# Delta-rule attention layer with two decayed states, plus a feed-forward branch

A Trainium2 kernel in raw Bass, and a series of changes to it. Each change is traced through the code, then its result is given.

The kernel first runs layer norms and a gated feed-forward network over 8 groups of 512 tokens, the last of which ends inside the attention, then attention over 64 blocks n, where `n % B` selects the sequence and `n // B` the group of heads. Every engine has its own instruction stream, and most run a pipelined `body(k)` that works on several blocks at once, from the projections of block `k + 3` to the output of block `k - 2`. The tensor engine projects k, q, two decay gates and v into the PSUM banks `PA0` and `PA1`, forms chunk products in `PR0` and `PR1`, and updates the states S and R through `SB` and `RB`. The scalar engine evaluates the exponentials and logarithms, the vector engine masks and scales, GpSimd builds the operands against the state and the small inverses, and DMAs rearrange blocks through DRAM. Explicit semaphores, most of them counted per block, order the handovers between engines and the reuse of buffers and banks across engines.

## The inputs

The reference program's inputs, by name, type and shape:

~~~text
L0_attn_x: float32 [16, 256, 128]
L0_attn_Wq: float32 [1024, 128]
L0_attn_Wk: float32 [1024, 128]
L0_attn_Wv: float32 [1024, 128]
L0_attn_Wa: float32 [1024, 128]
L0_attn_ba: float32 [1024]
L0_attn_Wb: float32 [16, 128]
L0_attn_bb: float32 [16]
L0_attn_Wg: float32 [16, 128]
L0_attn_bg: float32 [16]
L0_attn_WaR: float32 [1024, 128]
L0_attn_baR: float32 [1024]
L0_attn_Wo: float32 [128, 1024]
L0_attn_ln_w: float32 [128]
L0_attn_ln_b: float32 [128]
L0_ffn_w1_w: float32 [512, 128]
L0_ffn_w1_s: float32 [512]
L0_ffn_w2_w: float32 [512, 128]
L0_ffn_w2_s: float32 [512]
L0_ffn_h1_w: float32 [512, 512]
L0_ffn_h1_s: float32 [512]
L0_ffn_h2_w: float32 [512, 512]
L0_ffn_h2_s: float32 [512]
L0_ffn_w3_w: float32 [128, 512]
L0_ffn_w3_s: float32 [128]
~~~

## The kernel

This version passes the check below. Parts that the changes do not touch are left out, as marked.

~~~python
import math
from contextlib import ExitStack
import numpy as np
import concourse.bass as bass
from concourse import mybir
F32 = mybir.dt.float32
I32 = mybir.dt.int32
ALU = mybir.AluOpType
ACT = mybir.ActivationFunctionType
AX = mybir.AxisListType
P = 128
B, T, DM = 16, 256, 128
H, DH = 16, 64
DI = H * DH
HID = 512
NBLK = B * T // P
QD = H // 4
NQ = B * QD
LAST = NQ - 1
C = 64
NCH = T // C
SUB = 32
MID = SUB // 2 - 1
BASE = 16
NM = 2 * NCH * 2
RING = 4
EPS = 1e-5
NORM_SHIFT = 20
EXP_MAX = 180.0
RN_MAX = 1e12
LN_FLOOR = 1e-30
LN_EXP_SET = 6
FFN_TOK = 512
GROUPS = B * T // FFN_TOK
LANE_STEPS = 2 * (BASE - 1) + 1
OPS = 6
LANE_W = BASE * SUB
LANE_RUN = LANE_W - BASE
WCOLS = 5 * 256
KF_S, QF_S, KP_S, KF_R, QF_R = range(5)
M_ID, M_BD, M_TRI, M_Z0, M_Z1 = 0, 128, 256, 448, 480
NCONST = 512
LATE_COLS = 2 * 10 * (T - C) + 2 * T + 2 * 4 * (T - C) + 2 * NM * C + NM * SUB + 14 * P + 2 * T
SEMAPHORES = {
# ... lines 45 to 55 left out
    "zeroed": "GpSimd's zeros", "ready": "buffers of attention hold their zeros",
    "x_zeroed": "x_dram holds zeros",
    "w_loaded": "projection weights", "wo_loaded": "rows of Wo",
    "k_ps": "k in PSUM", "q_ps": "q in PSUM", "a_ps": "S's decay gate in PSUM", "n2_ps": "squared norms", "r_ps": "R's decay gate in PSUM",
    "v_ps": "v in PSUM, tokens on partitions", "k_sq": "squares of k", "q_sb": "q in SBUF", "ea_sb": "exp(-z) of S", "er_sb": "exp(-z) of R",
    "cl_s": "S's held in range", "cl_r": "R's held in range", "ls_sb": "log decays of S", "lr_sb": "log decays of R",
    "rn_ln": "their logarithms", "rn_sb": "one over the norms",
    "kn": "normed k", "cum": "running sums of log decays within a chunk (2)", "dm": "sums from the anchors",
    "dfar": "first halves' sums from the second anchor, and second anchor to chunk's end", "vt_sb": "v in SBUF",
    "e_rel": "decays from the anchor", "e_k": "decays to the anchor", "e_full": "decays from the chunk's begin, and of the chunk",
    "kdiag": "K^ of the own half", "kfar": "K^ of the first half for the second",
    "kk": "k's operands", "kp": "k's operands of the predictions", "qq": "q's operands", "kf": "k against the state", "ea1": "one over S's gate", "kfull": "operands against the state",
    "kend": "k decayed to the chunk's end", "k_out": "it is in DRAM", "k_in": "back with its halves of tokens on partitions (4 DMAs)", "kT": "turned",
# ... lines 69 to 80 left out
def constant_tiles():
    r = np.arange(P)[:, None]
    c = np.arange(P)[None, :]
    out = np.zeros((P, NCONST), np.float32)
    out[:, M_ID:M_ID + P] = r == c
    out[:, M_BD:M_BD + P] = (r // DH) == (c // DH)
    s, t = r % C, np.arange(C)[None, :]
    for kind, strict in enumerate((1, 0, 1)):
        out[:, M_TRI + kind * C:M_TRI + (kind + 1) * C] = s + strict <= t
    for i in range(2):
        out[:, M_Z0 + i * BASE:M_Z0 + (i + 1) * BASE] = (r // SUB % 2 == i) & (r % SUB < BASE)
    out[:, M_Z1:M_Z1 + SUB] = r % C < SUB
    return out
def delta_rule_layer(nc, x, win, woT, wbg_in, bbg_in, nb_in, lnw, lnb,
                     w1T, w2T, h1T, h2T, w3T, s1, s2, sh1, sh2, s3, consts, out):
    ctx = ExitStack()
    with ctx:
        def sb(name, cols, dt=F32, rows=P):
            return ctx.enter_context(nc.sbuf_tensor(name, [rows, cols], dt))
        bank = [ctx.enter_context(nc.psum_tensor(f"bank{i}", [P, 512], F32)) for i in range(8)]
        s = {name: ctx.enter_context(nc.semaphore(name)) for name in SEMAPHORES}
# ... lines 102 to 111 left out
        def v3(ap, a):
            return ap.rearrange("p (a c) -> p a c", a=a)
# ... lines 114 to 116 left out
        with ExitStack() as px:
            def sx(name, cols):
                return px.enter_context(nc.sbuf_tensor(name, [P, cols], F32))
            xa = sx("xa", B * T)
            xc = sx("xc", B * T)
            sq = sx("sq", B * T)
        def ring(name, n, cols):
            return [sb(f"{name}{i}", cols) for i in range(n)]
        AS = ring("AS", 3, NCH * 2 * 3 * C)
        AR = ring("AR", 3, NCH * 2 * 2 * C)
        rst = sb("rst", 2 * T)
        XF = sb("XF", NM * C)
        lane_x = sb("lane_x", LANE_W)
        lane_id = sb("lane_id", BASE * BASE)
        wts = ring("wt", 2, WCOLS)
        wo = sb("wo", 2 * DM)
        ea = sb("ea", 4 * T)
        with ExitStack() as pa:
            def sa(name, cols):
                return pa.enter_context(nc.sbuf_tensor(name, [P, cols], F32))
            hw1 = sa("hw1", 4 * HID)
# ... lines 138 to 151 left out
        with ExitStack() as pb:
            def sbb(name, cols, rows=P):
                return pb.enter_context(nc.sbuf_tensor(name, [rows, cols], F32))
# ... lines 155 to 170 left out
            KQF = ringb("KQF", 2, 10 * (T - C)) + KQF_late
# ... lines 172 to 190 left out
        k_dram = nc.dram_tensor("k_dram", (2, 4, SUB, 4 * (T - C)), F32).ap()
        n_dram = nc.dram_tensor("n_dram", (2, 4, NM, SUB, SUB), F32).ap()
        x_dram = nc.dram_tensor("x_dram", (2, 4, NM, SUB, SUB), F32).ap()
        PA0, PA1, PR0, PR1, IV, SB, RB, OB = bank
        hd = [slice(h * DH, (h + 1) * DH) for h in range(2)]
        def kqf(n, kind, p, c):
            o = (kind * 2 + p) * (T - C) + (c - 1) * C
            return KQF[n % RING][:, o:o + C]
        def prod(n, y, c, p, kind):
            o = ((c * 2 + p) * (3 - y) + kind) * C
            return (AS, AR)[y][n % 3][:, o:o + C]
# ... lines 202 to 204 left out
        def pc(t, p):
            return t[:, p * DH:(p + 1) * DH]
        def on(n):
            return 0 <= n <= LAST
        def need(eng, name, value):
            if value > 0:
                eng.wait_ge(s[name], value)
        @block.sync
        def _(sp):
# ... lines 214 to 227 left out
            sp.dma_start(wbg[:, :], wbg_in).then_inc(s["ld_small"], 16)
            for h in range(2):
                sp.dma_start(bbg[hd[h], :], bbg_in[h].partition_broadcast(DH)).then_inc(s["ld_small"], 16)
            sp.dma_start(nba[:, :], nb_in).then_inc(s["ld_small"], 16)
            sp.wait_ge(s["ready"], 1)
            sp.dma_start(x_dram.rearrange("r e m a b -> (r e m) (a b)"), XF[:, :]).then_inc(s["x_zeroed"], 16)
            def load_weights(g):
                need(sp, "v_ps", (g - 1) * B)
                sp.dma_start(wts[g % 2][:, :], win[g * P:(g + 1) * P, :]).then_inc(s["w_loaded"], 16)
            def load_wo(n):
                need(sp, "out_ps", n)
                sp.dma_start(v3(wo[:, :], 2), woT[(n // B) * 2 * P:(n // B + 1) * 2 * P, :].rearrange("(p r) m -> r p m", p=2)).then_inc(s["wo_loaded"], 16)
            def lanes_out(n):
                need(sp, "lane_step", (n + 1) * LANE_STEPS)
                need(sp, "x_in", (n - 1) * 4 * 16)
                if n == 0:
                    sp.wait_ge(s["x_zeroed"], 16)
                half_lanes = 4 * NM
                for j in range(2):
                    run = slice(j * (LANE_W + BASE), j * (LANE_W + BASE) + LANE_RUN)
                    sp.dma_start(x_dram[n % 2].rearrange("e m a b -> (e m) (a b)")[:, run],
                                 lane_x[j * half_lanes:(j + 1) * half_lanes, 0:LANE_RUN]).then_inc(s["x_out"], 16)
                need(sp, "x_out", (n + 1) * 2 * 16)
                need(sp, "nx0", n)
                need(sp, "zt", n)
                for e in range(4):
                    i = e % 2
                    sp.dma_start(v3(XF[e * SUB:(e + 1) * SUB, :], NM)[:, :, i * SUB:(i + 1) * SUB],
                                 x_dram[n % 2, e].rearrange("m a b -> a m b")).then_inc(s["x_in"], 16)
# ... lines 257 to 286 left out
                need(sp, "acc_add", n + 1)
                sp.dma_start(out[b * T:(b + 1) * T, :].rearrange("(n p) m -> p n m", p=P), v3(acc[:, b * T:(b + 1) * T], 2)).then_inc(s["stored"], 16)
            def body(k):
                b, l = on(k + 2), on(k + 1)
                if l:
                    lanes_out(k + 1)
                if on(k) and k % B == B // 2 and k // B + 1 < QD:
                    load_weights(k // B + 1)
                if on(k) and (k) % B == 0:
                    load_wo(k)
                if on(k - 2) and k - 2 >= (QD - 1) * B:
                    store(k - 2)
                if b:
                    blocks_out(k + 2, 0)
# ... lines 301 to 310 left out
        def _(pe):
# ... lines 312 to 320 left out
            def turn_xn(gr):
                pe.wait_ge(s["xn_ready"], 1 if gr == 0 else 2)
                turn(gr, xc, gr)
            def turn_xh(gr):
# ... lines 325 to 335 left out
            def first_layer(g):
# ... lines 337 to 339 left out
                for o in range(4):
# ... lines 341 to 344 left out
                    pe.matmul(bank[2 * (o % 2)][:, :], w1[:, o * P:(o + 1) * P], tok, start=True, stop=True)
                    pe.matmul(bank[2 * (o % 2) + 1][:, :], w2[:, o * P:(o + 1) * P], tok, start=True, stop=True).then_inc(s["up_ps"], 1)
            def second_layer(g):
                if g == 0:
# ... lines 349 to 408 left out
            pe.wait_ge(s["down_used"], GROUPS - 1)
            def late_second(o):
                for k in range(4):
                    ins = pe.matmul(bank[4 + o][:, :], hw1[:, k * HID + o * P:k * HID + (o + 1) * P], hA[:, k * FFN_TOK:(k + 1) * FFN_TOK], start=(k == 0), stop=(k == 3))
                ins.then_inc(s["g1_ps"], 1)
            def late_third(o):
                pe.wait_ge(s["g1_sb"], 4 * GROUPS)
                for k in range(4):
                    ins = pe.matmul(bank[4 + o][:, :], hw2[:, k * HID + o * P:k * HID + (o + 1) * P], hB[:, k * FFN_TOK:(k + 1) * FFN_TOK], start=(k == 0), stop=(k == 3))
                ins.then_inc(s["g2_ps"], 1)
            def late_last(tb):
                pe.wait_ge(s["g2_sb"], 4 * GROUPS)
                for k in range(4):
                    ins = pe.matmul(bank[6][:, tb * P:(tb + 1) * P], hA[:, k * FFN_TOK + tb * P:k * FFN_TOK + (tb + 1) * P], w3[:, k * DM:(k + 1) * DM], start=(k == 0), stop=(k == 3))
                if tb == 3:
                    ins.then_inc(s["down_ps"], 1)
            def xh(n):
                return xhT[:, (n % B) * T:(n % B + 1) * T]
            def wcol(n, kind, p):
                return wts[n // B % 2][:, kind * 256 + p * P:kind * 256 + (p + 1) * P]
            def project_kq(n):
                need(pe, "w_loaded", (n // B + 1) * 16)
                need(pe, "kn", n)
                need(pe, "vt_sb", n)
                for p in range(2):
                    ins = pe.matmul(PA0[:, p * T:(p + 1) * T], wcol(n, 1, p), xh(n), start=True, stop=True)
                ins.then_inc(s["k_ps"], 1)
                for p in range(2):
                    ins = pe.matmul(PA1[:, p * T:(p + 1) * T], wcol(n, 0, p), xh(n), start=True, stop=True)
                ins.then_inc(s["q_ps"], 1)
                if n == 0:
                    late_second(0)
                elif n == 1:
                    late_third(0)
            def project_a(n):
                need(pe, "q_sb", n + 1)
                for p in range(2):
                    ins = pe.matmul(PA1[:, p * T:(p + 1) * T], wcol(n, 2, p), xh(n), start=True, stop=True)
                ins.then_inc(s["a_ps"], 1)
                if n == 0:
                    late_second(1)
                elif n == 1:
                    late_third(1)
            def norms(n):
                need(pe, "k_sq", n + 1)
                need(pe, "er_sb", n + 1)
                pe.matmul(PA1[:, :], cst[:, M_BD:M_BD + P], ksq[:, :], start=True, stop=True).then_inc(s["n2_ps"], 1)
                if n == 0:
                    late_second(3)
                elif n == 1:
                    late_third(3)
            def project_r(n):
                need(pe, "ea_sb", n + 1)
                for p in range(2):
                    ins = pe.matmul(PA1[:, p * T:(p + 1) * T], wcol(n, 3, p), xh(n), start=True, stop=True)
                ins.then_inc(s["r_ps"], 1)
                if n == 0:
                    late_second(2)
                elif n == 1:
                    late_third(2)
            def project_v(n):
                need(pe, "rn_ln", n + 1)
                for c in range(NCH):
                    for h in range(2):
                        ins = pe.matmul(PA1[hd[h], c * P:(c + 1) * P], xh(n)[:, c * C:(c + 1) * C], wts[n // B % 2][:, 4 * 256 + h * P:4 * 256 + (h + 1) * P],
                                        start=True, stop=True)
                ins.then_inc(s["v_ps"], 1)
                if n == 1:
                    for tb in range(4):
                        late_last(tb)
            def products(n, g):
                y, chunks = (0, (g,)) if g < NCH else (1, (2 * (g - NCH), 2 * (g - NCH) + 1))
                kinds, kq_first = (3, 0) if y == 0 else (2, 3)
                dst = (PR0, PR1)[g % 2]
                need(pe, "kp", n + 1)
                need(pe, "qq", n + 1)
                need(pe, "kdiag", n + 1)
                need(pe, "kfar", n + 1)
                need(pe, "pr_sb", OPS * n + g - 1)
                for ci, c in enumerate(chunks):
                    for p in range(2):
                        m = (y * 2 + p) * NCH + c
                        o = (ci * 2 + p) * kinds * C
                        for i in range(2):
                            for h in range(2):
                                rhs = v3(kq[hd[h], :], 5)[:, kq_first:kq_first + kinds, p * T + c * C + i * SUB:p * T + c * C + (i + 1) * SUB]
# ... lines 495 to 520 left out
            def level1_nx(n):
                need(pe, "xc", n + 1)
                for y in range(2):
                    for c in range(NCH):
                        for p in range(2):
                            m = y * 2 * NCH + c * 2 + p
                            for h in range(2):
                                r, t = slice(h * C, h * C + SUB), slice(h * C + SUB, (h + 1) * C)
                                ins = pe.matmul(IV[t, m * SUB:(m + 1) * SUB], prod(n, y, c, p, 0)[r, SUB:C], Xc[r, m * SUB:(m + 1) * SUB],
                                                start=True, stop=True)
                ins.then_inc(s["nx1"], 1)
# ... lines 532 to 539 left out
            def s_w(n, c):
                need(pe, "ss_sb", 3 * n + c)
                need(pe, "r_sb", 4 * n + c)
                need(pe, "kfull", n + 1)
                for p in range(2):
                    for h in range(2):
                        ins = pe.matmul(pc(SB, p)[hd[h], :], kqf(n, KF_S, p, c)[hd[h], :], pc(Sst[c % 2], p)[hd[h], :], start=True, stop=True)
                ins.then_inc(s["sw_ps"], 1)
            def s_y(n, c):
                if c:
                    need(pe, "sw_sb", 3 * n + c)
                    w = wS[c % 2][:, :]
                else:
                    need(pe, "vt_sb", n + 1)
                    need(pe, "z1", n + 1)
                    need(pe, "r_sb", 4 * n)
                    w = vt[n % RING][:, 0:P]
                for p in range(2):
                    for h in range(2):
                        ins = pe.matmul(SB[hd[h], P + p * DH:P + (p + 1) * DH], zf(n, 0, c, p)[hd[h], :], pc(w, p)[hd[h], :], start=True, stop=True)
                ins.then_inc(s["sy_ps"], 1)
            def s_s(n, c):
                need(pe, "sy_sb", 4 * n + c + 1)
                need(pe, "kT", n + 1)
                for p in range(2):
                    for h in range(2):
                        o = (p * 3 + c) * C
                        ins = pe.matmul(SB[hd[h], 2 * P + p * DH:2 * P + (p + 1) * DH], kendT[n % 2][hd[h], o:o + C], pc(yS[c % 2], p)[hd[h], :],
                                        start=True, stop=True)
                ins.then_inc(s["ss_ps"], 1)
            def s_o(n, c):
                need(pe, "sy_sb", 4 * n + c + 1)
                if c == 0:
                    need(pe, "o_sb", n)
                for p in range(2):
                    for h in range(2):
                        o = OB[hd[h], c * P + p * C:c * P + (p + 1) * C]
                        pe.matmul(o, pc(yS[c % 2], p)[hd[h], :], prod(n, 0, c, p, 1)[hd[h], :], start=(c == 0 and p == 0), stop=False, skip_group_check=True)
                    if c:
                        for h in range(2):
                            o = OB[hd[h], c * P + p * C:c * P + (p + 1) * C]
                            pe.matmul(o, pc(Sst[c % 2], p)[hd[h], :], kqf(n, QF_S, p, c)[hd[h], :], start=False, stop=False, skip_group_check=True)
# ... lines 582 to 593 left out
            def r_w(n, c):
                need(pe, "rs_sb", 3 * n + c)
                need(pe, "ry_sb", 4 * n + c)
                need(pe, "kfull", n + 1)
                for p in range(2):
                    for h in range(2):
                        ins = pe.matmul(pc(RB, p)[hd[h], :], kqf(n, KF_R, p, c)[hd[h], :], pc(Rst[c % 2], p)[hd[h], :], start=True, stop=True)
                ins.then_inc(s["rw_ps"], 1)
# ... lines 602 to 613 left out
            def r_s(n, c):
                need(pe, "ry_sb", 4 * n + c + 1)
                need(pe, "kT", n + 1)
                for p in range(2):
                    for h in range(2):
                        o = (6 + p * 3 + c) * C
                        ins = pe.matmul(RB[hd[h], 2 * P + p * DH:2 * P + (p + 1) * DH], kendT[n % 2][hd[h], o:o + C], pc(yR[c % 2], p)[hd[h], :],
                                        start=True, stop=True)
                ins.then_inc(s["rs_ps"], 1)
            def r_o(n, c):
                need(pe, "ry_sb", 4 * n + c + 1)
                for p in range(2):
                    for h in range(2):
                        o = OB[hd[h], c * P + p * C:c * P + (p + 1) * C]
                        ins = pe.matmul(o, pc(yR[c % 2], p)[hd[h], :], prod(n, 1, c, p, 1)[hd[h], :], start=False, stop=(c == 0), skip_group_check=True)
                    if c:
                        for h in range(2):
                            o = OB[hd[h], c * P + p * C:c * P + (p + 1) * C]
                            ins = pe.matmul(o, pc(Rst[c % 2], p)[hd[h], :], kqf(n, QF_R, p, c)[hd[h], :], start=False, stop=True, skip_group_check=True)
                if c == 3:
                    ins.then_inc(s["o_ps"], 1)
            def project_out(n):
                need(pe, "o_sb", n + 1)
                need(pe, "wo_loaded", (n // B + 1) * 16)
                need(pe, "z1", min(n + 2, NQ))
                need(pe, "acc_add", n)
                for b in range(2):
                    for p in range(2):
                        ins = pe.matmul(IV[:, b * DM:(b + 1) * DM], oS[:, p * T + b * P:p * T + (b + 1) * P], wo[:, p * DM:(p + 1) * DM],
                                        start=(p == 0), stop=(p == 1))
                ins.then_inc(s["out_ps"], 1)
            def body(k):
# ... lines 646 to 655 left out
                if f:
                    r_w(k - 2, 3)
                if e:
                    s_y(k - 1, 0)
                if b:
                    norms(k + 2)
                if e:
                    s_s(k - 1, 0)
                if f:
                    r_y(k - 2, 3)
                if l:
                    products(k + 1, 1)
                if e:
# ... lines 669 to 682 left out
                if l:
                    products(k + 1, 4)
                if e:
                    s_o(k - 1, 0)
                    s_s(k - 1, 1)
                    r_s(k - 1, 0)
                if f:
                    project_out(k - 2)
                if e:
                    s_p(k - 1, 1)
                    r_w(k - 1, 1)
                if l:
                    products(k + 1, 5)
                if e:
                    r_o(k - 1, 0)
                    s_w(k - 1, 2)
                if b:
                    project_v(k + 2)
                if e:
                    s_y(k - 1, 2)
                    s_o(k - 1, 1)
                    r_y(k - 1, 1)
                    s_s(k - 1, 2)
                    s_o(k - 1, 2)
# ... lines 707 to 711 left out
                if d:
                    level0_nx(k)
                if e:
                    r_w(k - 1, 2)
                if a:
                    project_a(k + 3)
                if e:
                    s_w(k - 1, 3)
                if d:
                    level0_zd(k)
                if e:
                    r_y(k - 1, 2)
                    s_y(k - 1, 3)
                    r_o(k - 1, 1)
                if a:
                    project_r(k + 3)
                if d:
                    level1_nx(k)
            for k in range(-3, LAST + 3):
                body(k)
        @block.vector
        def _(dve):
# ... lines 734 to 738 left out
            def norm(i, src, cen, tmp, dst, lo, hi):
                def n3(t):
                    return t[:, lo * DM:hi * DM].rearrange("p (n m) -> p n m", n=hi - lo)
                def bc(col):
                    return col.unsqueeze(2).to_broadcast([P, hi - lo, DM])
                mean, var, std, rstd = (st[:, k * NBLK + lo:k * NBLK + hi] for k in range(4))
                link(dve.tensor_reduce(mean, n3(src), axis=AX.X, op=ALU.add))
                link(dve.tensor_scalar(mean, mean, 1.0 / DM, None, ALU.mult))
                link(dve.tensor_tensor(n3(cen), n3(src), bc(mean), ALU.subtract))
                link(dve.tensor_tensor(n3(tmp), n3(cen), n3(cen), ALU.mult))
                link(dve.tensor_reduce(var, n3(tmp), axis=AX.X, op=ALU.add))
                dve.tensor_scalar(var, var, 1.0 / DM, None, ALU.mult).then_inc(s["stat_ready"], 1)
                dve.wait_ge(s["rstd_sq"], i + 1)
                link(dve.reciprocal(rstd, std))
                dve.tensor_tensor(n3(dst), n3(cen), bc(rstd), ALU.mult).then_inc(s["xn_ready"], 1)
            def hidden(g):
                for o in range(4):
# ... lines 756 to 759 left out
                    dve.scalar_tensor_tensor(out=hA[:, o * FFN_TOK:(o + 1) * FFN_TOK], in0=bank[2 * (o % 2) + 1][:, :], scalar=sc[:, 4 + o:5 + o],
                                             in1=silu[:, o * FFN_TOK:(o + 1) * FFN_TOK], op0=ALU.mult, op1=ALU.mult).then_inc(s["h1_sb"], 1)
            def add_bias(half):
                dve.wait_ge(s["ld_small"], 16 * 6)
                dve.wait_ge(s["bg_ps"], half + 1)
                dve.tensor_tensor(v3(bsum[:, half * 512:(half + 1) * 512], 32), v3(bank[7][:, :], 32),
                                  bbg[:, :].unsqueeze(1).to_broadcast([P, 32, 4 * QD]), ALU.add).then_inc(s["bg_add"], 1)
            def add_ffn(g):
                dve.wait_ge(s["ld_w3"], 16 * 2)
                dve.wait_ge(s["down_ps"], g + 1)
                dve.tensor_tensor(v3(dn[:, :], 4), v3(bank[6][:, :], 4), s3b[:, :].unsqueeze(1).to_broadcast([P, 4, DM]), ALU.mult).then_inc(s["down_used"], 1)
                dve.wait_ge(s["down_used"], g + 1)
                dve.wait_ge(s["acc_init"], 1)
# ... lines 773 to 775 left out
            dve.memset(small[:, 1:2], 0.5 * NORM_SHIFT * math.log(2.0))
            dve.memset(small[:, 2:3], EPS).then_inc(s["consts_set"], 1)
            dve.wait_ge(s["ld_x0"], 16)
            norm(0, xa, xc, sq, xc, 0, 4)
            dve.wait_ge(s["ld_up"], 16 * 4)
            for g in range(GROUPS):
# ... lines 782 to 785 left out
                    dve.wait_ge(s["xn_ready"], 2)
                    dve.tensor_tensor(acc[:, :], xa[:, :], xc[:, :], ALU.add).then_inc(s["acc_init"], 1)
                elif g == 1:
                    dve.wait_ge(s["acc_init"], 1)
                    norm(2, xc, sq, xa, sq, 0, NBLK)
                    dve.wait_ge(s["ld_small"], 16 * 6)
                    dve.wait_ge(s["root_set"], 1)
                    dve.memset(small[:, 3:4], LN_FLOOR)
                    dve.tensor_scalar(nba[:, :], nba[:, :], -1.0, None, ALU.mult).then_inc(s["nba"], 1)
                elif g == 6:
                    add_bias(0)
                    add_bias(1)
                if g < GROUPS - 1:
                    add_ffn(g)
# ... lines 800 to 803 left out
            def clamp_s(n):
                need(dve, "ea_sb", n + 1)
                dve.tensor_scalar(ea[:, 0:2 * T], ea[:, 0:2 * T], EXP_MAX, None, ALU.min).then_inc(s["cl_s"], 1)
            def clamp_r(n):
                need(dve, "er_sb", n + 1)
                dve.tensor_scalar(ea[:, 2 * T:], ea[:, 2 * T:], EXP_MAX, None, ALU.min).then_inc(s["cl_r"], 1)
            def norm_k(n):
                need(dve, "rn_sb", n + 1)
                need(dve, "kfull", n)
                need(dve, "kfar", n)
                dve.scalar_tensor_tensor(out=kn[:, :], in0=n2[:, :], scalar=RN_MAX, in1=PA0[:, :], op0=ALU.min, op1=ALU.mult).then_inc(s["kn"], 1)
            def running_sums(n, y):
                need(dve, ("ls_sb", "lr_sb")[y], n + 1)
                if y == 0:
                    need(dve, "e_full", n)
                    need(dve, "dfar", n)
                o = slice(y * 2 * T, (y + 1) * 2 * T)
                dve.tensor_tensor_scan(cum[:, o], rst[:, :], dk[:, o], 0.0, ALU.mult, ALU.add).then_inc(s["cum"], 1)
            def from_anchors(n):
                need(dve, "cum", 2 * n + 2)
# ... lines 824 to 828 left out
            def scale_blocks(n, y):
                need(dve, "pr_sb", OPS * n + (NCH, OPS)[y])
                nv = (AS, AR)[y][n % 3][:, :].rearrange("p (c r k t) -> p c r k t", c=NCH, r=2, t=C)[:, :, :, 0, :]
                bv = betas[:, n * NM + y * 8:n * NM + y * 8 + 8].rearrange("p (r c) -> p c r", r=2).unsqueeze(3).to_broadcast([P, NCH, 2, C])
                dve.tensor_tensor(nv, nv, bv, ALU.mult).then_inc(s["n_sb"], 1)
            def own_half(n):
                need(dve, "e_k", n + 1)
# ... lines 836 to 841 left out
            def operands_k(n):
                need(dve, "e_rel", n + 1)
                need(dve, "kn", n + 1)
                need(dve, "pr_ps", OPS * n)
                dve.tensor_tensor(v3(kq[:, :], 5)[:, 0:4:3, :], v3(erel[:, :], 2), both(kn), ALU.mult).then_inc(s["kk"], 1)
            def operands_q(n):
                need(dve, "e_rel", n + 1)
                need(dve, "q_sb", n + 1)
                need(dve, "pr_ps", OPS * n)
                dve.tensor_tensor(v3(kq[:, :], 5)[:, 1:5:3, :], v3(erel[:, :], 2), both(q), ALU.mult).then_inc(s["qq"], 1)
            def operands_prev(n):
                need(dve, "kk", n + 1)
                kv = v3(kq[:, :], 5)
                dve.scalar_tensor_tensor(out=kv[:, 2], in0=ea[:, 0:2 * T], scalar=1.0, in1=kv[:, 0], op0=ALU.add, op1=ALU.mult).then_inc(s["kp"], 1)
            def mask_products(n, g):
                need(dve, "pr_ps", OPS * n + g + 1)
                src = (PR0, PR1)[g % 2]
                if g < NCH:
                    dst, kinds, reps = AS[n % 3][:, g * 6 * C:(g + 1) * 6 * C], 3, 2
                else:
                    dst, kinds, reps = AR[n % 3][:, (g - NCH) * 8 * C:(g - NCH + 1) * 8 * C], 2, 4
                mask = cst[:, M_TRI:M_TRI + kinds * C].bitcast(I32).unsqueeze(1).to_broadcast([P, reps, kinds * C])
                dve.copy_predicated(v3(dst, reps), mask, v3(src[:, 0:reps * kinds * C], reps)).then_inc(s["pr_sb"], 1)
                if n == 0 and g == OPS - 1:
                    add_ffn(GROUPS - 1)
# ... lines 867 to 892 left out
            def s_state(n, c):
                need(dve, "ss_ps", 3 * n + c + 1)
                if c == 0:
                    dve.tensor_copy(Sst[1][:, :], SB[:, 2 * P:3 * P]).then_inc(s["ss_sb"], 1)
                else:
                    need(dve, "ss_sb", 3 * n + c)
                    need(dve, "e_full", n + 1)
                    for p in range(2):
                        ins = dve.scalar_tensor_tensor(out=pc(Sst[(c + 1) % 2], p), in0=pc(Sst[c % 2], p), scalar=dec[n % RING][:, p * NCH + c:p * NCH + c + 1],
                                                       in1=SB[:, 2 * P + p * DH:2 * P + (p + 1) * DH], op0=ALU.mult, op1=ALU.add)
                    ins.then_inc(s["ss_sb"], 1)
# ... lines 904 to 909 left out
            def r_right(n, c):
                need(dve, "rw_ps", 3 * n + c)
                need(dve, "r_sb", 4 * n + c + 1)
                dve.tensor_tensor(wR[c % 2][:, :], rS[c % 2][:, :], RB[:, 0:P], ALU.subtract).then_inc(s["rw_sb"], 1)
# ... lines 914 to 925 left out
            def s_solved(n, c):
                need(dve, "sy_ps", 4 * n + c + 1)
                bv = betas[:, n * NM + 0 + c:n * NM + 0 + c + 5:4]
                dve.tensor_tensor(v3(yS[c % 2][:, :], 2), v3(SB[:, P:2 * P], 2), bv.unsqueeze(2).to_broadcast([P, 2, DH]), ALU.mult).then_inc(s["sy_sb"], 1)
            def r_solved(n, c):
                need(dve, "ry_ps", 4 * n + c + 1)
                bv = betas[:, n * NM + 8 + c:n * NM + 8 + c + 5:4]
                dve.tensor_tensor(v3(yR[c % 2][:, :], 2), v3(RB[:, P:2 * P], 2), bv.unsqueeze(2).to_broadcast([P, 2, DH]), ALU.mult).then_inc(s["ry_sb"], 1)
            def add_out(n):
                need(dve, "out_ps", n + 1)
# ... lines 936 to 938 left out
            def body(k):
# ... lines 940 to 973 left out
                if d:
                    s_solved(k, 0)
                if b:
                    mask_products(k + 2, 0)
                if e:
                    r_right(k - 1, 3)
                if d:
                    s_state(k, 0)
                if e:
                    r_solved(k - 1, 3)
                if d:
                    s_clip(k, 0)
                if b:
# ... lines 987 to 1028 left out
        def _(pool):
# ... lines 1030 to 1036 left out
            def against_state(n):
# ... lines 1038 to 1046 left out
                def late(t):
                    return v3(t[:, :], 2)[:, :, C:].unsqueeze(1).to_broadcast([P, 2, 2, T - C])
                pool.tensor_tensor(kv[:, KF_S:KF_R + 1:3], ef, late(kn), ALU.mult).then_inc(s["kf"], 1)
                pool.tensor_tensor(kv[:, QF_S:QF_R + 1:3], ef, late(q), ALU.mult)
                need(pool, "kf", n + 1)
# ... lines 1052 to 1060 left out
            def small_inverses(n):
                L = P
# ... lines 1063 to 1075 left out
            def body(k):
                a, b = on(k + 3), on(k + 2)
                if a:
                    far(k + 3)
                    against_state(k + 3)
                    far_half(k + 3)
                if b:
                    small_inverses(k + 2)
# ... lines 1084 to 1102 left out
        def _(act):
            act.dma_start(cst[:, :], consts).then_inc(s["ld_const"], 16)
            act.dma_start(w2[:, :], w2T).then_inc(s["ld_up"], 16)
            act.dma_start(xa[:, 4 * DM:].rearrange("p (n m) -> p n m", n=NBLK - 4), x[4 * P:, :].rearrange("(n p) m -> p n m", p=P)).then_inc(s["ld_x"], 16)
            act.wait_ge(s["consts_set"], 1)
            act.activation(small[:, 3:4], small[:, 2:3], ACT.Sqrt, bias=small[:, 2:3]).then_inc(s["root_set"], 1)
            def roots(i, lo, hi):
                act.wait_ge(s["stat_ready"], i + 1)
                act.activation(st[:, 2 * NBLK + lo:2 * NBLK + hi], st[:, NBLK + lo:NBLK + hi], ACT.Sqrt, bias=small[:, 2:3]).then_inc(s["rstd_sq"], 1)
            def keep_xn(gr):
                act.wait_ge(s["xnT_ps"], gr + 1)
                act.activation(xnT[:, gr * 512:(gr + 1) * 512], bank[7][:, :], ACT.Copy).then_inc(s["xnT_sb"], 1)
            def keep_xh(gr):
                act.wait_ge(s["ld_small"], 16 * 6)
                act.wait_ge(s["xnT_ps"], 8 + gr + 1)
                act.activation(xhT[:, gr * 512:(gr + 1) * 512], bank[7][:, :], ACT.Identity, scale=lnp[:, 0:1], bias=lnp[:, 1:2]).then_inc(s["xnT_sb"], 1)
            def squash(half):
                act.wait_ge(s["bg_add"], half + 1)
# ... lines 1121 to 1126 left out
            def silus(g):
                for o in range(4):
                    act.wait_ge(s["up_ps"], 4 * g + o + 1)
                    act.activation(silu[:, o * FFN_TOK:(o + 1) * FFN_TOK], bank[2 * (o % 2)][:, :], ACT.Silu, scale=sc[:, o:o + 1]).then_inc(s["silu_sb"], 1)
            def gelus(g, layer):
                for o in range(4):
                    act.wait_ge(s[("g1_ps", "g2_ps")[layer]], 4 * g + o + 1)
                    act.activation((hB, hA)[layer][:, o * FFN_TOK:(o + 1) * FFN_TOK], bank[4 + o % 2][:, :], ACT.Gelu,
                                   scale=sc[:, 8 + 4 * layer + o:9 + 4 * layer + o]).then_inc(s[("g1_sb", "g2_sb")[layer]], 1)
                    if g < 2 and layer == 1 and o == g:
                        roots(g + 1, *((4, NBLK) if g == 0 else (0, NBLK)))
# ... lines 1138 to 1162 left out
                    keep_xn(3 * g + 1)
                elif 3 <= g <= 4:
                    keep_xh(3 * g - 7)
            act.wait_ge(s["h1_sb"], 4 * GROUPS)
            act.wait_ge(s["ready"], 1)
            act.wait_ge(s["nba"], 1)
            def load_ln_exp():
                act.add_instruction(mybir.InstLoadActFuncSet(act_func_set_id=LN_EXP_SET, name=nc.get_next_instruction_name()))
            def late_gelus(layer):
                for o in range(4):
                    act.wait_ge(s[("g1_ps", "g2_ps")[layer]], 4 * (GROUPS - 1) + o + 1)
                    act.activation((hB, hA)[layer][:, o * FFN_TOK:(o + 1) * FFN_TOK], bank[4 + o][:, :], ACT.Gelu,
                                   scale=sc[:, 8 + 4 * layer + o:9 + 4 * layer + o]).then_inc(s[("g1_sb", "g2_sb")[layer]], 1)
                load_ln_exp()
            def squares(n):
                need(act, "k_ps", n + 1)
                for name in ("kfull", "kfar", "kdiag", "kk"):
                    need(act, name, n)
                act.activation(ksq[:, :], PA0[:, :], ACT.Square).then_inc(s["k_sq"], 1)
            def copy_q(n):
                need(act, "q_ps", n + 1)
                need(act, "qq", n)
                need(act, "kfull", n)
                act.activation(q[:, :], PA1[:, :], ACT.Copy).then_inc(s["q_sb"], 1)
            def gate(n, y):
                need(act, ("a_ps", "r_ps")[y], n + 1)
                if y == 0:
                    need(act, "kp", n)
                    need(act, "kfull", n)
                for p in range(2):
                    col = (n // B) * 4 + y * 2 + p
                    ins = act.activation(ea[:, (y * 2 + p) * T:(y * 2 + p + 1) * T], PA1[:, p * T:(p + 1) * T], ACT.Exp, scale=-1.0, bias=nba[:, col:col + 1])
                ins.then_inc(s[("ea_sb", "er_sb")[y]], 1)
                if n < 2 and y == 1:
                    late_gelus(n)
            def gate_inverse(n):
                need(act, "cl_s", n + 1)
                need(act, "kfull", n)
                act.activation(v3(ea1[:, :], 2), v3(ea[:, 0:2 * T], 2)[:, :, C:], ACT.Identity, bias=small[:, 0:1]).then_inc(s["ea1"], 1)
            def log_decay(n, y):
                need(act, ("cl_s", "cl_r")[y], n + 1)
                need(act, "zd0", n - 2)
                o = slice(y * 2 * T, (y + 1) * 2 * T)
                act.activation(dk[:, o], ea[:, o], ACT.Ln, bias=small[:, 0:1]).then_inc(s[("ls_sb", "lr_sb")[y]], 1)
            def norms(n):
                need(act, "n2_ps", n + 1)
                need(act, "kn", n)
                act.activation(n2[:, :], PA1[:, :], ACT.Ln, scale=float(2 ** NORM_SHIFT), bias=small[:, 3:4]).then_inc(s["rn_ln"], 1)
                need(act, "rn_ln", n + 1)
                act.activation(n2[:, :], n2[:, :], ACT.Exp, scale=-0.5, bias=small[:, 1:2]).then_inc(s["rn_sb"], 1)
            def copy_v(n):
                need(act, "v_ps", n + 1)
                need(act, "sr_sub", 4 * (n - RING + 1))
                if n == 3:
                    act.wait_ge(s["ffn_added"], GROUPS)
                act.activation(vt[n % RING][:, :], PA1[:, :], ACT.Copy).then_inc(s["vt_sb"], 1)
            def from_begin(n):
                need(act, "cum", 2 * n + 2)
                need(act, "kfull", n)
                need(act, "ss_sb", 3 * (n - RING + 1))
                need(act, "rs_sb", 3 * (n - RING + 1))
                act.activation(dec[n % RING][:, :], v3(cum[:, :], NM)[:, :, C - 1], ACT.Exp, scale=-1.0)
                act.activation(v3(efull[:, :], 4), v3(cum[:, :], 4)[:, :, C:], ACT.Exp, scale=-1.0).then_inc(s["e_full"], 1)
            def from_anchor(n):
                need(act, "dm", n + 1)
                need(act, "kp", n)
                need(act, "qq", n)
                act.activation(erel[:, :], dk[:, 0:4 * T], ACT.Exp, scale=-1.0).then_inc(s["e_rel"], 1)
            def to_anchor(n):
                need(act, "dm", n + 1)
                need(act, "dfar", n + 1)
                need(act, "kdiag", n)
                need(act, "kend", n)
                act.activation(ek[:, :], dk[:, :], ACT.Exp).then_inc(s["e_k"], 1)
            def to_end(n):
                need(act, "kdiag", n + 1)
# ... lines 1239 to 1246 left out
            def level0(n):
                need(act, "nx0", n + 1)
                need(act, "e_k", min(n + 3, NQ))
                need(act, "e_rel", min(n + 3, NQ))
                act.activation(v4(P0[:, 0:NM * C], NM, 2)[:, :, :, 0:BASE], v4(IV[:, :], NM, 2), ACT.Copy, scale=-1.0).then_inc(s["p0_sb"], 1)
            def level1(n):
                need(act, "nx1", n + 1)
                if n == 0:
                    act.wait_ge(s["ffn_added"], GROUPS)
                act.activation(P1[:, :], IV[:, :], ACT.Copy, scale=-1.0).then_inc(s["p1_sb"], 1)
            def copy_out(n):
                need(act, "o_ps", n + 1)
# ... lines 1259 to 1281 left out
                    copy_out(k - 1)
                if b:
                    to_end(k + 2)
                if a:
                    from_begin(k + 3)
                    to_anchor(k + 3)
            load_ln_exp()
            for k in range(-3, LAST + 3):
                body(k)
def kernel(**inputs):
    import concourse.bacc as _bacc
    from concourse import mybir as _mybir
    from concourse.bass_utils import run_bass_kernel_spmd as _run
# ... lines 1295 to 1305 left out
        "w1T": a["ffn_w1_w"].T, "w2T": a["ffn_w2_w"].T, "h1T": a["ffn_h1_w"].T, "h2T": a["ffn_h2_w"].T,
        "w3T": a["ffn_w3_w"].T,
        **{n: a[k].reshape(HID // P, P).T for n, k in (("s1", "ffn_w1_s"), ("s2", "ffn_w2_s"), ("sh1", "ffn_h1_s"), ("sh2", "ffn_h2_s"))},
        "s3": a["ffn_w3_s"],
        "consts": constant_tiles().reshape(P, NCONST),
    }
    nc = _bacc.Bacc("TRN2", target_bir_lowering=False, num_devices=1, dynamic_dma_scratch_size=8192)
    feed, args = {}, []
    for name, w in arrays.items():
        w = np.ascontiguousarray(w)
        feed[f"in_{name}"] = w
        args.append(nc.dram_tensor(f"in_{name}", w.shape, _mybir.dt.from_np(w.dtype), kind="ExternalInput").ap())
    out = nc.dram_tensor("out_y", (B * T, DM), F32, kind="ExternalOutput").ap()
# ... lines 1319 to 1322 left out
~~~

## The check

Each version is built for the chip and then run in the instruction-level simulator with its race detector on. The run must end, and the outputs must be finite and agree with the reference within bounds. A version can fail by a data race (a PSUM bank conflict among them), a semaphore race, a deadlock, NaN or inf, wrong values, a read of memory that it has not written, or a refusal by the build. The simulator fills memory that was never written with NaN and refuses most reads of bytes that still belong to an earlier tile.

## Change 1, to the kernel above

~~~diff
--- before.py
+++ after.py
@@ -128,7 +128,7 @@
         XF = sb("XF", NM * C)
         lane_x = sb("lane_x", LANE_W)
         lane_id = sb("lane_id", BASE * BASE)
-        wts = ring("wt", 2, WCOLS)
+        wt = sb("wt", WCOLS)
         wo = sb("wo", 2 * DM)
         ea = sb("ea", 4 * T)
         with ExitStack() as pa:
@@ -231,9 +231,9 @@
             sp.dma_start(nba[:, :], nb_in).then_inc(s["ld_small"], 16)
             sp.wait_ge(s["ready"], 1)
             sp.dma_start(x_dram.rearrange("r e m a b -> (r e m) (a b)"), XF[:, :]).then_inc(s["x_zeroed"], 16)
-            def load_weights(g):
-                need(sp, "v_ps", (g - 1) * B)
-                sp.dma_start(wts[g % 2][:, :], win[g * P:(g + 1) * P, :]).then_inc(s["w_loaded"], 16)
+            def load_weights(n):
+                need(sp, "v_ps", n)
+                sp.dma_start(wt[:, :], win[(n // B) * P:(n // B + 1) * P, :]).then_inc(s["w_loaded"], 16)
             def load_wo(n):
                 need(sp, "out_ps", n)
                 sp.dma_start(v3(wo[:, :], 2), woT[(n // B) * 2 * P:(n // B + 1) * 2 * P, :].rearrange("(p r) m -> r p m", p=2)).then_inc(s["wo_loaded"], 16)
@@ -290,8 +290,8 @@
                 b, l = on(k + 2), on(k + 1)
                 if l:
                     lanes_out(k + 1)
-                if on(k) and k % B == B // 2 and k // B + 1 < QD:
-                    load_weights(k // B + 1)
+                if on(k + 4) and (k + 4) % B == 0:
+                    load_weights(k + 4)
                 if on(k) and (k) % B == 0:
                     load_wo(k)
                 if on(k - 2) and k - 2 >= (QD - 1) * B:
@@ -424,17 +424,17 @@
                     ins.then_inc(s["down_ps"], 1)
             def xh(n):
                 return xhT[:, (n % B) * T:(n % B + 1) * T]
-            def wcol(n, kind, p):
-                return wts[n // B % 2][:, kind * 256 + p * P:kind * 256 + (p + 1) * P]
+            def wcol(kind, p):
+                return wt[:, kind * 256 + p * P:kind * 256 + (p + 1) * P]
             def project_kq(n):
                 need(pe, "w_loaded", (n // B + 1) * 16)
                 need(pe, "kn", n)
                 need(pe, "vt_sb", n)
                 for p in range(2):
-                    ins = pe.matmul(PA0[:, p * T:(p + 1) * T], wcol(n, 1, p), xh(n), start=True, stop=True)
+                    ins = pe.matmul(PA0[:, p * T:(p + 1) * T], wcol(1, p), xh(n), start=True, stop=True)
                 ins.then_inc(s["k_ps"], 1)
                 for p in range(2):
-                    ins = pe.matmul(PA1[:, p * T:(p + 1) * T], wcol(n, 0, p), xh(n), start=True, stop=True)
+                    ins = pe.matmul(PA1[:, p * T:(p + 1) * T], wcol(0, p), xh(n), start=True, stop=True)
                 ins.then_inc(s["q_ps"], 1)
                 if n == 0:
                     late_second(0)
@@ -443,7 +443,7 @@
             def project_a(n):
                 need(pe, "q_sb", n + 1)
                 for p in range(2):
-                    ins = pe.matmul(PA1[:, p * T:(p + 1) * T], wcol(n, 2, p), xh(n), start=True, stop=True)
+                    ins = pe.matmul(PA1[:, p * T:(p + 1) * T], wcol(2, p), xh(n), start=True, stop=True)
                 ins.then_inc(s["a_ps"], 1)
                 if n == 0:
                     late_second(1)
@@ -460,17 +460,25 @@
             def project_r(n):
                 need(pe, "ea_sb", n + 1)
                 for p in range(2):
-                    ins = pe.matmul(PA1[:, p * T:(p + 1) * T], wcol(n, 3, p), xh(n), start=True, stop=True)
+                    ins = pe.matmul(PA1[:, p * T:(p + 1) * T], wcol(3, p), xh(n), start=True, stop=True)
                 ins.then_inc(s["r_ps"], 1)
                 if n == 0:
                     late_second(2)
                 elif n == 1:
                     late_third(2)
+            def norms(n):
+                need(pe, "k_sq", n + 1)
+                need(pe, "q_sb", n + 1)
+                pe.matmul(PA1[:, :], cst[:, M_BD:M_BD + P], ksq[:, :], start=True, stop=True).then_inc(s["n2_ps"], 1)
+                if n == 0:
+                    late_second(3)
+                elif n == 1:
+                    late_third(3)
             def project_v(n):
-                need(pe, "rn_ln", n + 1)
+                need(pe, "er_sb", n + 1)
                 for c in range(NCH):
                     for h in range(2):
-                        ins = pe.matmul(PA1[hd[h], c * P:(c + 1) * P], xh(n)[:, c * C:(c + 1) * C], wts[n // B % 2][:, 4 * 256 + h * P:4 * 256 + (h + 1) * P],
+                        ins = pe.matmul(PR1[hd[h], c * P:(c + 1) * P], xh(n)[:, c * C:(c + 1) * C], wt[:, 4 * 256 + h * P:4 * 256 + (h + 1) * P],
                                         start=True, stop=True)
                 ins.then_inc(s["v_ps"], 1)
                 if n == 1:
@@ -484,7 +492,12 @@
                 need(pe, "qq", n + 1)
                 need(pe, "kdiag", n + 1)
                 need(pe, "kfar", n + 1)
-                need(pe, "pr_sb", OPS * n + g - 1)
+                if g == 0:
+                    need(pe, "ea_sb", min(n + 2, NQ))
+                elif g == 1:
+                    need(pe, "vt_sb", min(n + 2, NQ))
+                else:
+                    need(pe, "pr_sb", OPS * n + g - 1)
                 for ci, c in enumerate(chunks):
                     for p in range(2):
                         m = (y * 2 + p) * NCH + c
@@ -659,6 +672,7 @@
                     s_y(k - 1, 0)
                 if b:
                     norms(k + 2)
+                    project_v(k + 2)
                 if e:
                     s_s(k - 1, 0)
                 if f:
@@ -1309,7 +1323,7 @@
         "s3": a["ffn_w3_s"],
         "consts": constant_tiles().reshape(P, NCONST),
     }
-    nc = _bacc.Bacc("TRN2", target_bir_lowering=False, num_devices=1, dynamic_dma_scratch_size=8192)
+    nc = _bacc.Bacc("TRN2", target_bir_lowering=False, num_devices=1)
     feed, args = {}, []
     for name, w in arrays.items():
         w = np.ascontiguousarray(w)
~~~

The change keeps projection weights in one buffer, `wt`, enlarges the DMA scratch, sends `project_v` to `PR1`, adds a call after `norms` beside the existing one, and revises the waits of `norms`, `project_v` and `products`. Two things are to be checked: whether `copy_v` reads the bank that `project_v` writes, and whether `gate` has read R's gate out of `PA1` before `norms` writes there.

`copy_v` runs `act.activation(vt[n % RING][:, :], PA1[:, :], ACT.Copy)` after `v_ps`. `project_v` now writes `PR1`, bank 3, while `PA1` is bank 1. So `vt` would receive whatever `PA1` holds, not v. This fault is met second: `project_v(0)` awaits `er_sb` at 1, so `copy_v(0)` can run only after `gate(0, 1)`.

The diff defines `norms` a second time in the tensor engine's block, and `body` calls the later definition. It awaits `k_sq` and `q_sb` at n + 1, and no longer `er_sb`. `project_r(0)` in `body(-3)` fills `PA1` and raises `r_ps`; `gate(0, 1)` awaits that and reads `PA1` in two halves. `norms(0)` follows in `body(-2)`.

`q_sb` reached 1 before `project_a(0)` could start, and `k_sq` marks squares of `PA0`, which the scalar engine issues ahead of `gate(0, 1)`. Neither covers the gate's read. The matmul of `norms(0)` and the gate's Exp both use bank 1 on the same partitions unordered, which the Trainium skill's page "PSUM — Partial Sum Buffer" says is not arbitrated.

Verdict: it fails with a data race.

Result: the version failed with a data race.

~~~text
PsumBankConflict: PSUM bank conflict (core 0): Activation READ(bank1) and the earlier PE WRITE(bank1) both use PSUM bank 1, partitions 0-31, and nothing orders them: the earlier instruction is PE instruction #613 and engine Activation is only synchronized with PE instructions through #608. Two engines may not access one 2048-byte PSUM bank within the same 32-partition quadrant at the same time, reads included and whether or not their bytes overlap (here partitions 0-127 on PE and 0-127 on Activation): the bank is one single-ported RAM per partition and the hardware does not arbitrate. On trn2 the NEFF runs to completion and NRT reports TRAINIUM_NC_ERROR_TYPE_PSUM_COLLISION (NRT_EXEC_COMPLETED_WITH_ERR, code 1004), a colliding read can return corrupted data and a colliding Activation or DVE write is mostly dropped; measured for every pairing of a PE write, an Activation read or write and a DVE read or write in one block, clean across quadrants and across banks. Order the two with a semaphore wait, or put them on different banks. (neuron-cc's scheduler fences such pairs, in a pass concourse does not run; Tile serializes the accesses to each PSUM bank.)
[cut]
~~~

## Change 2, to the kernel above

~~~diff
--- before.py
+++ after.py
@@ -128,7 +128,7 @@
         XF = sb("XF", NM * C)
         lane_x = sb("lane_x", LANE_W)
         lane_id = sb("lane_id", BASE * BASE)
-        wts = ring("wt", 2, WCOLS)
+        wt = sb("wt", WCOLS)
         wo = sb("wo", 2 * DM)
         ea = sb("ea", 4 * T)
         with ExitStack() as pa:
@@ -231,9 +231,9 @@
             sp.dma_start(nba[:, :], nb_in).then_inc(s["ld_small"], 16)
             sp.wait_ge(s["ready"], 1)
             sp.dma_start(x_dram.rearrange("r e m a b -> (r e m) (a b)"), XF[:, :]).then_inc(s["x_zeroed"], 16)
-            def load_weights(g):
-                need(sp, "v_ps", (g - 1) * B)
-                sp.dma_start(wts[g % 2][:, :], win[g * P:(g + 1) * P, :]).then_inc(s["w_loaded"], 16)
+            def load_weights(n):
+                need(sp, "v_ps", n)
+                sp.dma_start(wt[:, :], win[(n // B) * P:(n // B + 1) * P, :]).then_inc(s["w_loaded"], 16)
             def load_wo(n):
                 need(sp, "out_ps", n)
                 sp.dma_start(v3(wo[:, :], 2), woT[(n // B) * 2 * P:(n // B + 1) * 2 * P, :].rearrange("(p r) m -> r p m", p=2)).then_inc(s["wo_loaded"], 16)
@@ -290,8 +290,8 @@
                 b, l = on(k + 2), on(k + 1)
                 if l:
                     lanes_out(k + 1)
-                if on(k) and k % B == B // 2 and k // B + 1 < QD:
-                    load_weights(k // B + 1)
+                if on(k + 4) and (k + 4) % B == 0:
+                    load_weights(k + 4)
                 if on(k) and (k) % B == 0:
                     load_wo(k)
                 if on(k - 2) and k - 2 >= (QD - 1) * B:
@@ -424,17 +424,17 @@
                     ins.then_inc(s["down_ps"], 1)
             def xh(n):
                 return xhT[:, (n % B) * T:(n % B + 1) * T]
-            def wcol(n, kind, p):
-                return wts[n // B % 2][:, kind * 256 + p * P:kind * 256 + (p + 1) * P]
+            def wcol(kind, p):
+                return wt[:, kind * 256 + p * P:kind * 256 + (p + 1) * P]
             def project_kq(n):
                 need(pe, "w_loaded", (n // B + 1) * 16)
                 need(pe, "kn", n)
                 need(pe, "vt_sb", n)
                 for p in range(2):
-                    ins = pe.matmul(PA0[:, p * T:(p + 1) * T], wcol(n, 1, p), xh(n), start=True, stop=True)
+                    ins = pe.matmul(PA0[:, p * T:(p + 1) * T], wcol(1, p), xh(n), start=True, stop=True)
                 ins.then_inc(s["k_ps"], 1)
                 for p in range(2):
-                    ins = pe.matmul(PA1[:, p * T:(p + 1) * T], wcol(n, 0, p), xh(n), start=True, stop=True)
+                    ins = pe.matmul(PA1[:, p * T:(p + 1) * T], wcol(0, p), xh(n), start=True, stop=True)
                 ins.then_inc(s["q_ps"], 1)
                 if n == 0:
                     late_second(0)
@@ -443,7 +443,7 @@
             def project_a(n):
                 need(pe, "q_sb", n + 1)
                 for p in range(2):
-                    ins = pe.matmul(PA1[:, p * T:(p + 1) * T], wcol(n, 2, p), xh(n), start=True, stop=True)
+                    ins = pe.matmul(PA1[:, p * T:(p + 1) * T], wcol(2, p), xh(n), start=True, stop=True)
                 ins.then_inc(s["a_ps"], 1)
                 if n == 0:
                     late_second(1)
@@ -460,7 +460,7 @@
             def project_r(n):
                 need(pe, "ea_sb", n + 1)
                 for p in range(2):
-                    ins = pe.matmul(PA1[:, p * T:(p + 1) * T], wcol(n, 3, p), xh(n), start=True, stop=True)
+                    ins = pe.matmul(PA1[:, p * T:(p + 1) * T], wcol(3, p), xh(n), start=True, stop=True)
                 ins.then_inc(s["r_ps"], 1)
                 if n == 0:
                     late_second(2)
@@ -470,7 +470,7 @@
                 need(pe, "rn_ln", n + 1)
                 for c in range(NCH):
                     for h in range(2):
-                        ins = pe.matmul(PA1[hd[h], c * P:(c + 1) * P], xh(n)[:, c * C:(c + 1) * C], wts[n // B % 2][:, 4 * 256 + h * P:4 * 256 + (h + 1) * P],
+                        ins = pe.matmul(PA1[hd[h], c * P:(c + 1) * P], xh(n)[:, c * C:(c + 1) * C], wt[:, 4 * 256 + h * P:4 * 256 + (h + 1) * P],
                                         start=True, stop=True)
                 ins.then_inc(s["v_ps"], 1)
                 if n == 1:
@@ -789,8 +789,6 @@
                     dve.wait_ge(s["acc_init"], 1)
                     norm(2, xc, sq, xa, sq, 0, NBLK)
                     dve.wait_ge(s["ld_small"], 16 * 6)
-                    dve.wait_ge(s["root_set"], 1)
-                    dve.memset(small[:, 3:4], LN_FLOOR)
                     dve.tensor_scalar(nba[:, :], nba[:, :], -1.0, None, ALU.mult).then_inc(s["nba"], 1)
                 elif g == 6:
                     add_bias(0)
@@ -1309,7 +1307,7 @@
         "s3": a["ffn_w3_s"],
         "consts": constant_tiles().reshape(P, NCONST),
     }
-    nc = _bacc.Bacc("TRN2", target_bir_lowering=False, num_devices=1, dynamic_dma_scratch_size=8192)
+    nc = _bacc.Bacc("TRN2", target_bir_lowering=False, num_devices=1)
     feed, args = {}, []
     for name, w in arrays.items():
         w = np.ascontiguousarray(w)
~~~

The change replaces the two-buffer ring `wts` by one buffer `wt`, loads each weight group after the first later, restores the default DMA scratch size, and drops the `LN_FLOOR` memset of `small[:, 3:4]`. Two things are to be checked: whether every projection reading `wt` has finished before `load_weights` overwrites it, and whether `small[:, 3:4]` holds a suitable bias when the `Ln` of `norms` reads it.

`load_weights(n)` executes `need(sp, "v_ps", n)`, and `(k + 4) % B == 0` selects n = 16, 32, 48 in the loop. `project_v` raises `v_ps` once per block, so 16 means that `project_v(15)` has ended. That call awaited `rn_ln` at 16, hence `n2_ps` at 16, and the tensor engine's `norms(15)` awaited `er_sb` at 16. `er_sb` needs `project_r(15)`, which awaited `ea_sb` and so `project_a(15)`, which awaited `q_sb` and so `project_kq(15)`. Every reader of `wt` is done. Parked on that wait in `body(12)`, the sync engine has issued `lanes_out(13)`, and the next DMAs are those of `blocks_out(14, 0)`; `project_v(15)` stands in the tensor engine's `body(13)`, where no printed step ahead of it awaits a DMA of block 14. In the other direction `project_kq(16)` awaits `w_loaded` at 32, two loads.

`small[:, 3:4]` is written by the scalar engine's `ACT.Sqrt` of 1e-5 + 1e-5, giving 4.5e-3. `roots(2)`, behind it on the same queue, raises `rstd_sq` to 3; `norm(2, xc, sq, xa, sq, 0, NBLK)` awaits that before `nba`, and the scalar engine awaits `nba` before attention. So the bias is written and settled. Beside the scale 2^20 it adds 4.3e-9 to a squared norm, which keeps the logarithm finite and shifts the inverse norm by under 1e-5 of its value for squared norms above 2.2e-4.

Verdict: it passes the check.

Result: the version passed the check.

## Change 3, on top of change 2

~~~diff
--- before.py
+++ after.py
@@ -59,7 +59,7 @@
     "k_ps": "k in PSUM", "q_ps": "q in PSUM", "a_ps": "S's decay gate in PSUM", "n2_ps": "squared norms", "r_ps": "R's decay gate in PSUM",
     "v_ps": "v in PSUM, tokens on partitions", "k_sq": "squares of k", "q_sb": "q in SBUF", "ea_sb": "exp(-z) of S", "er_sb": "exp(-z) of R",
     "cl_s": "S's held in range", "cl_r": "R's held in range", "ls_sb": "log decays of S", "lr_sb": "log decays of R",
-    "rn_ln": "their logarithms", "rn_sb": "one over the norms",
+    "n2_cl": "squared norms held above the floor", "rn_ln": "their logarithms", "rn_sb": "one over the norms",
     "kn": "normed k", "cum": "running sums of log decays within a chunk (2)", "dm": "sums from the anchors",
     "dfar": "first halves' sums from the second anchor, and second anchor to chunk's end", "vt_sb": "v in SBUF",
     "e_rel": "decays from the anchor", "e_k": "decays to the anchor", "e_full": "decays from the chunk's begin, and of the chunk",
@@ -458,9 +458,9 @@
                 elif n == 1:
                     late_third(3)
             def project_r(n):
-                need(pe, "ea_sb", n + 1)
+                need(pe, "pr_sb", OPS * (n - 1))
                 for p in range(2):
-                    ins = pe.matmul(PA1[:, p * T:(p + 1) * T], wcol(3, p), xh(n), start=True, stop=True)
+                    ins = pe.matmul(PR1[:, p * T:(p + 1) * T], wcol(3, p), xh(n), start=True, stop=True)
                 ins.then_inc(s["r_ps"], 1)
                 if n == 0:
                     late_second(2)
@@ -485,6 +485,8 @@
                 need(pe, "kdiag", n + 1)
                 need(pe, "kfar", n + 1)
                 need(pe, "pr_sb", OPS * n + g - 1)
+                if g == 1:
+                    need(pe, "er_sb", min(n + 2, NQ))
                 for ci, c in enumerate(chunks):
                     for p in range(2):
                         m = (y * 2 + p) * NCH + c
@@ -715,6 +717,7 @@
                     r_w(k - 1, 2)
                 if a:
                     project_a(k + 3)
+                    project_r(k + 3)
                 if e:
                     s_w(k - 1, 3)
                 if d:
@@ -723,8 +726,6 @@
                     r_y(k - 1, 2)
                     s_y(k - 1, 3)
                     r_o(k - 1, 1)
-                if a:
-                    project_r(k + 3)
                 if d:
                     level1_nx(k)
             for k in range(-3, LAST + 3):
@@ -789,6 +790,8 @@
                     dve.wait_ge(s["acc_init"], 1)
                     norm(2, xc, sq, xa, sq, 0, NBLK)
                     dve.wait_ge(s["ld_small"], 16 * 6)
+                    dve.wait_ge(s["root_set"], 1)
+                    dve.memset(small[:, 3:4], LN_FLOOR)
                     dve.tensor_scalar(nba[:, :], nba[:, :], -1.0, None, ALU.mult).then_inc(s["nba"], 1)
                 elif g == 6:
                     add_bias(0)
@@ -1189,7 +1192,7 @@
                     need(act, "kfull", n)
                 for p in range(2):
                     col = (n // B) * 4 + y * 2 + p
-                    ins = act.activation(ea[:, (y * 2 + p) * T:(y * 2 + p + 1) * T], PA1[:, p * T:(p + 1) * T], ACT.Exp, scale=-1.0, bias=nba[:, col:col + 1])
+                    ins = act.activation(ea[:, (y * 2 + p) * T:(y * 2 + p + 1) * T], (PA1, PR1)[y][:, p * T:(p + 1) * T], ACT.Exp, scale=-1.0, bias=nba[:, col:col + 1])
                 ins.then_inc(s[("ea_sb", "er_sb")[y]], 1)
                 if n < 2 and y == 1:
                     late_gelus(n)
~~~

The change projects R's gate into `PR1` directly after `project_a`, points `gate` there, adjusts the waits of `project_r` and `products`, restores the `LN_FLOOR` memset, and declares `n2_cl`. Two things are to be checked: whether `pr_sb` and `er_sb` keep `project_r` and `products` from overwriting unread data in `PR1`, and whether work queued ahead of those waits suffices to satisfy them.

`products` writes `(PR0, PR1)[g % 2]`, so `PR1` holds g = 1, 3, 5. `project_r(k + 3)` awaits `pr_sb` at 6 * (k + 2), which counts every mask through `mask_products(k + 1, 5)`, the last reader of `PR1`. The next writer, `products(k + 2, 1)`, awaits `er_sb` at k + 4, so `gate(k + 3, 1)` has read `PR1`. For block 0, `project_a(0)` has awaited `q_sb`, and the scalar engine passes `h1_sb` at 32 before `copy_q(0)`, so the feed-forward reads of bank 3 are over. For block 1 the wait is for 0, but `norms(0)`, ahead of `project_r(1)` in `body(-2)`, has awaited `er_sb` at 1, so `gate(0, 1)` has read `PR1`. `norms(n)` still follows both gates: `project_r` used to await `ea_sb`, so the scalar queue, unchanged here, must hold `gate(n, 0)` ahead of `gate(n, 1)`.

`pr_sb` at 6 * (k + 2) needs `pr_ps` at that count, from `products(k + 1, 5)`, issued earlier in the same `body(k)`. `er_sb` at k + 4 needs `project_r(k + 3)`, issued one body before `products(k + 2, 1)`. `min(n + 2, NQ)` caps the wait at 64, the number of gates. The memset precedes `nba`, and no line waits on `n2_cl`.

Verdict: it passes the check.

Result: the version passed the check.
